# A change to a kernel

A Trainium2 kernel in raw Bass. Each change is traced through the code before it is run; then its result is given, and at the end why.

## The inputs

The reference program's inputs, by name, type and shape:

~~~text
L0_attn_a_hidden_states: float32 [2, 2048, 256]
L0_attn_a_Wq: float32 [256, 256]
L0_attn_a_Wk: float32 [256, 256]
L0_attn_a_Wv: float32 [256, 256]
L0_attn_a_Wc: float32 [256, 256]
L0_attn_a_terrace_mix: float32 [64]
L0_attn_a_index_decays: float32 [16, 64]
L0_attn_a_mega_decays: float32 [16]
L0_attn_b_w_gate: float32 [256, 4]
L0_attn_b_w_q: float32 [256, 128]
L0_attn_b_w_k: float32 [4, 256, 128]
L0_attn_b_w_v: float32 [4, 256, 256]
L0_attn_b_w_gk1: float32 [4, 256, 16]
L0_attn_b_w_gk2: float32 [4, 16, 128]
L0_attn_b_b_gk: float32 [4, 128]
L0_attn_b_w_ks: float32 [256, 128]
L0_attn_b_w_vs: float32 [256, 256]
L0_attn_b_w_gk1s: float32 [256, 16]
L0_attn_b_w_gk2s: float32 [16, 128]
L0_attn_b_b_gks: float32 [128]
L0_attn_b_w_g: float32 [256, 256]
L0_attn_b_w_o: float32 [256, 256]
L0_attn_b_norm_w: float32 [64]
L0_ffn_gate_w: float32 [16, 256]
L0_ffn_w_gate: float32 [16, 256, 128]
L0_ffn_w_up: float32 [16, 256, 128]
L0_ffn_w_down: float32 [16, 128, 256]
L0_ffn_ws_gate: float32 [256, 128]
L0_ffn_ws_up: float32 [256, 128]
L0_ffn_ws_down: float32 [128, 256]
~~~

## The kernel

This version passes the check below. Parts that the changes do not touch are left out, as marked.

~~~python
import numpy as np
import concourse.bass as bass
from concourse import mybir
from contextlib import ExitStack
F32 = mybir.dt.float32
BF16 = mybir.dt.bfloat16
U32 = mybir.dt.uint32
ALU = mybir.AluOpType
ACT = mybir.ActivationFunctionType
AX = mybir.AxisListType
ds = bass.ds
P = 128
B, L, D = 2, 2048, 256
T = B * L
# ... lines 15 to 28 left out
class Mem:
# ... lines 30 to 33 left out
    def sb(self, name, shape, dt=F32):
        return self.ctx.enter_context(self.nc.sbuf_tensor(self.tag + name, shape, dt))
    def ps(self, name, shape, dt=F32):
        return self.ctx.enter_context(self.nc.psum_tensor(self.tag + name, shape, dt))
    def sem(self, name):
        self.sems.append(self.nc.alloc_semaphore(self.tag + name))
        return self.sems[-1]
# ... lines 41 to 53 left out
def phase_project(nc, x, wq, wk, wv, q_parts, k_parts, q_full, k_tok, v_tok, terrace_mix, index_decays, mega_decays,
                  tw, eid, decay, stream, sq, sk, kh, vh, vs,
                  ident, identb, mask):
    with ExitStack() as ctx:
        m = Mem(nc, ctx, "pj_")
        G = 4
# ... lines 60 to 97 left out
        def _(sp):
# ... lines 99 to 112 left out
            for n in range(NS):
# ... lines 114 to 123 left out
                if n == NSB + 2:
                    slot = 0
                    for p, reps in enumerate(K_REPS):
# ... lines 127 to 133 left out
                for i, j in enumerate(ORDER):
# ... lines 135 to 377 left out
def phase_attend(nc, q_parts, k_parts, k_tok, v_tok, tw, eid, decay, sq, sk, kh, vh, vs, ident, identb, mask, Y, kv_dram, x, q_full, wc, kvc,
                 q0, x0, wc_s, own, state, keep):
    with ExitStack() as ctx:
# ... lines 381 to 391 left out
        def blocks(q):
            every = [(s, j, c0, w) for s, t in enumerate(QUADS[q]) for j, (c0, w) in enumerate(chunks(t))]
# ... lines 394 to 440 left out
        def _(sp):
            def load_qk(n):
# ... lines 443 to 449 left out
                for part, reps in enumerate(K_REPS):
# ... lines 451 to 577 left out
        def _(act):
# ... lines 579 to 590 left out
            def exps(g, k):
# ... lines 592 to 594 left out
                for i, (s, j, c0, w) in enumerate(units[q][k - 1]):
# ... lines 596 to 726 left out
        def _(pe):
# ... lines 728 to 748 left out
            def scores(g, k):
# ... lines 750 to 753 left out
                for i, (s, j, c0, w) in enumerate(units[q][k - 1]):
# ... lines 755 to 780 left out
            def values(g):
# ... lines 782 to 788 left out
                for s, t in enumerate(QUADS[q]):
# ... lines 790 to 800 left out
            def sums(g, s, parts):
# ... lines 802 to 811 left out
                for j, (c0, w) in enumerate(chunks(t)):
# ... lines 813 to 887 left out
def phase_merge(nc, x, q_full, Y, kvc, q0, x0, wc_s, kv_dram, own, state, keep, hx, K):
    with ExitStack() as ctx:
        m = Mem(nc, ctx, "mg_")
        G = 2
# ... lines 892 to 958 left out
        def _(act):
            for n in range(NS):
# ... lines 961 to 964 left out
                if n >= 7 and n % 2 and (n - 7) // 2 < K:
                    k = (n - 7) // 2
                    act.wait_ge(s_rstd, 4 * (k + 1))
                    for a in range(k * 4, (k + 1) * 4):
                        nc.scalar.activation(hx[:, a, 0:D], Y[:, a, :], ACT.Identity, bias=nbias[:, a:a + 1],
# ... lines 970 to 976 left out
                    dve.wait_ge(s_T, n - 1)
                nc.vector.scalar_tensor_tensor(y[:, n % 2, :], lin[n % 2][:, :], keep[:, 0:1],
                                               Y[:, n * G:(n + 1) * G, :].rearrange("p t d -> p (t d)"), ALU.mult,
                                               ALU.add).then_inc(s_y, 1)
            def add_rows(n):
                c, half = n // 2, n % 2
                if n >= 2 and half == 0:
                    dve.wait_ge(x_in[c], 16)
                dve.wait_ge(s_zmm, n + 1)
                nc.vector.tensor_tensor(Y[:, n * G:(n + 1) * G, :].rearrange("p t d -> p (t d)"),
                                        p_z[n % 2][:, :], residual(n).rearrange("p t d -> p (t d)"), ALU.add
                                        ).then_inc(s_z, 1)
            def stats_of(k):
                dve.wait_ge(s_z, 2 * k + 2)
                for a in range(k * 4, (k + 1) * 4):
                    nc.vector.bn_stats(stats[:, a, :], Y[:, a, :]).then_inc(s_stat, 1)
                dve.wait_ge(s_stat, (k + 1) * 4)
                for a in range(k * 4, (k + 1) * 4):
                    nc.vector.bn_aggr(mv[:, a, :], stats[:, a, :]).then_inc(s_var, 1)
            blend(0)
            blend(1)
            for n in range(NS):
                if n + 2 < NS:
                    blend(n + 2)
                add_rows(n)
                if n >= 2 and n % 2 == 0 and n // 2 - 1 < K:
                    stats_of(n // 2 - 1)
        @block.tensor
        def _(pe):
            def outputs(n):
                if n >= 2 and n % 2 == 0:
                    pe.wait_ge(q_in[n // 2], 16)
                if n >= 2:
                    pe.wait_ge(s_state, KC * (n - 1))
                    pe.wait_ge(s_y, n - 1)
                for t in range(G):
                    for j in range(KC):
                        for s in range(2):
                            ins = nc.tensor.matmul(lin[n % 2][s * SEG:(s + 1) * SEG, t * D + j * P:t * D + (j + 1) * P],
                                                   queries(n, j, t, s),
                                                   state[:, n % 2, j, 2 * t + s, :, :].rearrange("p h e -> p (h e)"),
                                                   start=True, stop=True)
                ins.then_inc(s_lin, 1)
            def turn(n):
                if n == 0:
                    pe.wait_ge(made, 2)
                pe.wait_ge(s_y, n + 1)
                if n >= 2:
                    pe.wait_ge(s_yT, n - 1)
                for k in range(KC):
                    for t in range(G):
                        ins = nc.tensor.transpose(p_T[n % 2][:, k, t * P:(t + 1) * P],
                                                  y[:, n % 2, t * D + k * P:t * D + (k + 1) * P], ident[:, :])
                ins.then_inc(s_T, 1)
            def project(n):
                pe.wait_ge(s_yT, n + 1)
                if n >= 2:
                    pe.wait_ge(s_z, n - 1)
                for t in range(G):
                    for k in range(KC):
                        ins = nc.tensor.matmul(p_z[n % 2][:, t * D:(t + 1) * D], yT[:, n % 2, k, t * P:(t + 1) * P],
                                               wc_s[:, k, :], start=(k == 0), stop=(k == KC - 1))
                ins.then_inc(s_zmm, 1)
            outputs(0)
            outputs(1)
            turn(0)
            for n in range(NS):
                if n + 2 < NS:
                    outputs(n + 2)
                if n + 1 < NS:
                    turn(n + 1)
                project(n)
NE, MH, TOPK = 16, 128, 2
ROUTE_SCALE = 2.5
MIN_SUM = 1e-20
NTT = T // P
REGION = T + P
HOME = NE * REGION
# ... lines 1055 to 1060 stand in the diff
        I32 = mybir.dt.int32
        G = 4
        W = G * P
        NS = T // W
        NB = 6
        SETS = ((1, 2), (2, 4), (4, NS)) if K == 1 else ((4, 6), (6, NS))
        LAST = len(SETS) - 1
        NY = 4
        TG = 2
        NTS = NTT // TG
        NYH, NYO = NTT * XW // (TG * TOPK * D), 4
        ident = m.sb("ident", [P, P])
        ones_h, ones = m.sb("ones_h", [P, P], BF16), m.sb("ones", [P, P])
        tri_h = m.sb("tri_h", [P, P], BF16)
        iota_e, iota_i = m.sb("iota_e", [P, NE]), m.sb("iota_i", [P, NE], I32)
        iota_p, iota_pi = m.sb("iota_p", [P, 1]), m.sb("iota_pi", [P, 1], I32)
        home = m.sb("home", [P, NE])
        tok_i = m.sb("tok_i", [P, NTT], I32)
        empty = m.sb("empty", [P, XW])
        gw = m.sb("gw", [P, KC, NE])
        wgu = m.sb("wgu", [P, KC, (NE + 1) * 2 * MH])
        wd = m.sb("wd", [P, (NE + 1) * D])
        slot = m.sb("slot", [P, NTT, TOPK], U32)
        stats, mv = m.sb("stats", [P, NTT, 6]), m.sb("mv", [P, NTT, 2])
        rstd, shift, nbias = m.sb("rstd", [P, NTT]), m.sb("shift", [P, NTT]), m.sb("nbias", [P, NTT])
        varied, half = m.sb("varied", [P, NTT]), m.sb("half", [P, NTT])
        hT = m.sb("hT", [P, 2, KC, W])
        ex, ex1, sc = m.sb("ex", [P, G, NE]), m.sb("ex1", [P, G, NE]), m.sb("sc", [P, G, NE])
        top, idx = m.sb("top", [P, G, 8]), m.sb("idx", [P, G, 8], U32)
        idx_f = m.sb("idx_f", [P, G, TOPK])
        tsum, tinv = m.sb("tsum", [P, G]), m.sb("tinv", [P, G])
        oh = m.sb("oh", [P, G, TOPK, NE])
        sel = m.sb("sel", [P, G, NE], BF16)
        here, run = m.sb("here", [P, NE]), m.sb("run", [P, 2, NE], BF16)
        rank, mine = m.sb("rank", [P, G, NE]), m.sb("mine", [P, G, TOPK, NE])
        slot_f = m.sb("slot_f", [P, G, TOPK])
        act_g, hid = m.sb("act_g", [P, W]), m.sb("hid", [P, W])
        cnt_i = m.sb("cnt_i", [P, NE], I32)
        pad_at = m.sb("pad_at", [P, NE], I32)
        tiles = m.sb("tiles", [P, 2, 2 * NE])
        before, step_at = m.sb("before", [P, NE]), m.sb("step_at", [P, NE])
        pe_j, row_j = m.sb("pe_j", [P, 1]), m.sb("row_j", [P, 1])
        spread = m.sb("spread", [P, 2, P])
        e_tab = m.sb("e_tab", [P, P])
        w_at, row_at = m.sb("w_at", [P, P], I32), m.sb("row_at", [P, P], I32)
        xg = m.sb("xg", [P, NB, XW])
        xT = m.sb("xT", [P, 2, KC, P])
        sg, hd = m.sb("sg", [P, 2, P]), m.sb("hd", [P, 2, P])
        hdT = m.sb("hdT", [P, 2, P])
        ysb = m.sb("ysb", [P, NY, D])
        dst = m.sb("dst", [P, NTILE, 1], U32)
        if x_out is None:
            blank = m.sb("blank", [P, BLANK, XW])
        else:
            yin = m.sb("yin", [P, NYO, TG, TOPK * D])
        bank = [m.ps(f"b{j}", [P, W]) for j in range(8)]
        p_T, p_l, p_c, p_g, p_u, p_d = bank[0:2], bank[2], bank[3], bank[4], bank[5], bank[6:8]
        made, gate_in, shared_in, gu_in, down_in, dummy_out = (
            m.sem(k) for k in ("made", "gate_in", "shared_in", "gu_in", "down_in", "dummy_out"))
        s_stat, s_var, s_rstd, s_hn = (m.sem(k) for k in ("stat", "var", "rstd", "hn"))
        s_T, s_hT, s_log, s_ex, s_chain = (m.sem(k) for k in ("T", "hT", "log", "ex", "chain"))
        s_top, s_e2, s_sel, s_run, s_cnt, s_slot = (m.sem(k) for k in ("top", "e2", "sel", "run", "cnt", "slot"))
        s_gu, s_act, s_hid, s_dn, s_acc, s_mine = (m.sem(k) for k in ("gu", "silu", "hid", "dn", "acc", "mine"))
        sent = m.sem("sent")
        s_n, s_tab, s_spread, s_pad = m.sem("n"), m.sem("tab"), m.sem("spread"), m.sem("pad")
        pad_out = [m.sem("pad_out0"), m.sem("pad_out1")]
        got = [m.sem(f"got{u}") for u in range(NB)]
        s_dst, s_xT, s_xTs, s_GU, s_sg, s_hd, s_hT2, s_hTs, s_D, s_y = (
            m.sem(k) for k in ("dst", "xT", "xTs", "GU", "sg", "hd", "hT2", "hTs", "D", "y"))
        y_sent = [m.sem(f"y_sent{u}") for u in range(NY)]
        y_in = [m.sem(f"y_in{u}") for u in range(NYH + NYO)]
        s_mix, stored, blanked, cleared = m.sem("mix"), m.sem("stored"), m.sem("blanked"), m.sem("cleared")
        block = ctx.enter_context(nc.Block())
        def tail_rows(i):
            u = i % (NYH + NYO)
            if u >= NYH:
                return yin[:, u - NYH, :, :]
            flat = hx[:, :, :].rearrange("p t n -> p (t n)")
            at = u * TG * TOPK * D
            return flat[:, at:at + TG * TOPK * D].rearrange("p (t d) -> p t d", t=TG)
        @block.sync
        def _(sp):
            sp.dma_start(gw[:, :, :], gate).then_inc(gate_in, 16)
            sp.dma_start(wgu[:, :, NE * D:(NE + 1) * D], w_gu[:, :, NE * D:(NE + 1) * D]).then_inc(shared_in, 16)
            sp.dma_start(wd[:, NE * D:(NE + 1) * D], w_down[:, NE * D:(NE + 1) * D]).then_inc(shared_in, 16)
            sp.dma_start(wgu[:, :, 0:NE * D], w_gu[:, :, 0:NE * D]).then_inc(gu_in, 16)
            sp.dma_start(wd[:, 0:NE * D], w_down[:, 0:NE * D]).then_inc(down_in, 16)
            sp.wait_ge(made, 10)
            sp.dma_start(xs[HOME:HOME + P, :], empty[:, :]).then_inc(dummy_out, 16)
            sp.wait_ge(s_pad, 1)
            for e in range(0, NE, 2):
                at = sp.value_load(pad_at[0:1, e:e + 1], min_val=0, max_val=HOME - P)
                sp.dma_start(xs[ds(at, P), :], empty[:, :]).then_inc(pad_out[0], 16)
            sp.wait_ge(s_tab, 11)
            sp.wait_ge(sent, 2 * NTT * 16)
            sp.wait_ge(dummy_out, 16)
            for u in range(2):
                sp.wait_ge(pad_out[u], NE // 2 * 16)
            for t in range(NTILE):
                at = sp.value_load(row_at[0:1, t:t + 1], min_val=0, max_val=HOME)
                if t >= NB:
                    sp.wait_ge(s_xT, t - NB + 1)
                    sp.wait_ge(s_dst, t - NB + 1)
                sp.dma_start(xg[:, t % NB, :], xs[ds(at, P), :]).then_inc(got[t % NB], 16)
                if x_out is None and t % 4 == 3 and t < 64:
                    c = t // 4
                    sp.wait_ge(blanked, 4)
                    sp.dma_start(memory_rows[c * P * BLANK:(c + 1) * P * BLANK, :].rearrange("(p r) n -> p r n", p=P),
                                 blank[:, :, :]).then_inc(cleared, 16)
            for u in range(NY):
                sp.wait_ge(y_sent[u], (NTILE - u + NY - 1) // NY * 16)
            if x_out is None:
                sp.wait_ge(cleared, 16 * 16)
                return
            for i in range(NTS):
                if i >= NYH + NYO:
                    sp.wait_ge(s_mix, (i - NYH - NYO + 1) * TG * TOPK)
                sp.dma_start(tail_rows(i), rows(yb, i * TG * P, TG)).then_inc(y_in[i % (NYH + NYO)], 16)
            sp.wait_ge(stored, NTS * 16)
        @block.gpsimd
        def _(pool):
            make_identity(pool, ident, made)
            pool.memset(half[:, :], -0.5).then_inc(made, 1)
            pool.iota(iota_i[:, :], pattern=[[1, NE]], base=0, channel_multiplier=0).then_inc(made, 1)
            pool.iota(iota_pi[:, :], pattern=[[0, 1]], base=0, channel_multiplier=1).then_inc(made, 1)
            pool.iota(tok_i[:, :], pattern=[[TOPK * P, NTT]], base=0, channel_multiplier=TOPK).then_inc(made, 1)
            pool.memset(ones[:, :], 1.0).then_inc(made, 1)
            pool.memset(tri_h[:, :], 1.0).then_inc(made, 1)
            pool.memset(empty[:, :], 0.0).then_inc(made, 1)
            pool.wait_ge(made, 9)
            pool.memset(empty[:, D:D + 1], float(2 * TOPK * T)).then_inc(made, 1)
            pool.memset(ones_h[:, :], 1.0).then_inc(made, 1)
            pool.affine_select(out=tri_h[:, :], in_=tri_h[:, :], compare_op=ALU.is_gt, fill=0.0, base=0,
                               pattern=[[1, P]], channel_multiplier=-1).then_inc(made, 1)
            pool.tensor_copy(iota_e[:, :], iota_i[:, :]).then_inc(made, 1)
            pool.tensor_copy(iota_p[:, :], iota_pi[:, :]).then_inc(made, 1)
            pool.tensor_copy(hx[:, :, D], tok_i[:, :]).then_inc(made, 1)
            pool.memset(run[:, 0, :], 0.0).then_inc(made, 1)
            pool.memset(tiles[:, :, :], 0.0).then_inc(made, 1)
            pool.wait_ge(made, 13)
            pool.tensor_scalar(home[:, :], iota_e[:, :], float(REGION), None, ALU.mult).then_inc(made, 1)
            pool.wait_ge(made, 18)
            def scale_of(k):
                a, z = SETS[k][0] * G, SETS[k][1] * G
                pool.wait_ge(s_var, z - K * G)
                pool.tensor_scalar(varied[:, a:z], mv[:, a:z, 1], LN_EPS, None, ALU.add).then_inc(s_rstd, 1)
                pool.wait_ge(s_rstd, 4 * k + 1)
                pool.tensor_tensor(rstd[:, a:z], varied[:, a:z], half[:, a:z], ALU.pow).then_inc(s_rstd, 1)
                pool.wait_ge(s_rstd, 4 * k + 2)
                pool.tensor_tensor(shift[:, a:z], mv[:, a:z, 0], rstd[:, a:z], ALU.mult).then_inc(s_rstd, 1)
                pool.wait_ge(s_rstd, 4 * k + 3)
                pool.tensor_scalar(nbias[:, a:z], shift[:, a:z], -1.0, None, ALU.mult).then_inc(s_rstd, 1)
            for k in range(LAST):
                scale_of(k)
            for n in range(NS):
                if n == 1:
                    scale_of(LAST)
                if n >= K:
# ... lines 1219 to 1228 stand in the diff
                pool.wait_ge(s_dst, t + 1)
                pool.wait_ge(s_y, t + 1)
                pool.indirect_dma_start(out=yb.rearrange("t (j d) -> (t j) d", j=TOPK),
                                        out_offset=bass.IndirectOffsetOnAxis(ap=dst[:, t, :], axis=0),
                                        in_=ysb[:, t % NY, :], in_offset=None, bounds_check=TOPK * T - 1,
                                        oob_is_err=False).then_inc(y_sent[t % NY], 16)
        @block.scalar
        def _(act):
            def front(n):
                act.wait_ge(s_rstd, 4 * (1 + sum(n >= z for _, z in SETS)))
                for t in range(G):
                    nc.scalar.activation(hx[:, n * G + t, 0:D], acc[:, n * G + t, :], ACT.Identity,
                                         bias=nbias[:, n * G + t:n * G + t + 1],
                                         scale=rstd[:, n * G + t:n * G + t + 1]).then_inc(s_hn, 1)
            def silu(n):
                act.wait_ge(s_gu, n + 1)
                if n:
                    act.wait_ge(s_hid, n)
                nc.scalar.activation(act_g[:, :], p_g[:, :], ACT.Silu).then_inc(s_act, 1)
            for n in range(NS):
                u = n % 2
                for k in range(KC):
                    act.wait_ge(s_T, n * KC + k + 1)
                    if k == 0 and n >= 2:
                        act.wait_ge(s_gu, n - 1)
                    nc.scalar.copy(hT[:, u, k, :], p_T[k][:, :]).then_inc(s_hT, 1)
                if n + 1 < NS and n + 1 >= K and n:
                    front(n + 1)
                if n:
                    silu(n - 1)
                act.wait_ge(s_log, n + 1)
                nc.scalar.activation(ex[:, :, :], p_l[:, 0:G * NE].rearrange("p (g e) -> p g e", g=G), ACT.Exp,
                                     scale=-1.0).then_inc(s_ex, 1)
                if n == 0 and K == 1:
                    front(1)
            silu(NS - 1)
            act.wait_ge(s_pad, 1)
            for e in range(1, NE, 2):
                at = act.value_load(pad_at[0:1, e:e + 1], min_val=0, max_val=HOME - P)
                act.dma_start(xs[ds(at, P), :], empty[:, :]).then_inc(pad_out[1], 16)
            for t in range(NTILE + 1):
                if t < NTILE:
                    act.wait_ge(s_xT, t + 1)
                    if t >= 2:
                        act.wait_ge(s_GU, t - 1)
                    nc.scalar.copy(xT[:, t % 2, :, :].rearrange("p k t -> p (k t)"), p_T[t % 2][:, 0:D]).then_inc(s_xTs, 1)
                if t >= 1:
                    act.wait_ge(s_GU, t)
                    if t >= 3:
                        act.wait_ge(s_hd, t - 2)
                    nc.scalar.activation(sg[:, (t - 1) % 2, :], bank[4 + (t - 1) % 2][:, 0:MH], ACT.Silu).then_inc(s_sg, 1)
            for i in range(NTS if x_out is not None else 0):
                act.wait_ge(s_mix, (i + 1) * TG * TOPK)
                act.dma_start(rows(x_out, i * TG * P, TG), acc[:, i * TG:(i + 1) * TG, :]).then_inc(stored, 16)
        @block.vector
        def _(dve):
            def stats_of(n):
                for a in range(n * G, (n + 1) * G):
                    nc.vector.bn_stats(stats[:, a, :], acc[:, a, :]).then_inc(s_stat, 1)
                dve.wait_ge(s_stat, (n + 1 - K) * G)
                for a in range(n * G, (n + 1) * G):
                    nc.vector.bn_aggr(mv[:, a, :], stats[:, a, :]).then_inc(s_var, 1)
            CH = 10
            def hidden(n):
                dve.wait_ge(s_act, n + 1)
                if n:
                    dve.wait_ge(s_dn, 2 * n)
                nc.vector.tensor_tensor(hid[:, :], act_g[:, :], p_u[:, :], ALU.mult).then_inc(s_hid, 1)
            def add_shared(n):
                for half in range(2):
                    dve.wait_ge(s_dn, 2 * n + half + 1)
                    at = n * G + half * G // 2
                    nc.vector.tensor_tensor(acc[:, at:at + G // 2, :].rearrange("p t d -> p (t d)"), p_d[half][:, :],
                                            acc[:, at:at + G // 2, :].rearrange("p t d -> p (t d)"), ALU.add
                                            ).then_inc(s_acc, 1)
            for n in range(K, SETS[LAST][0]):
                stats_of(n)
            dve.wait_ge(made, 18)
            for n in range(NS):
# ... lines 1308 to 1331 left out
                nc.vector.tensor_copy(hx[:, t0:t1, D + 1], idx_f[:, :, 1]).then_inc(s_e2, 1)
# ... lines 1333 to 1369 left out
            for i, reach in enumerate((1, 2, 4, 8)):
# ... lines 1371 to 1426 left out
        def _(pe):
            pe.wait_ge(made, 2)
            def turn(n):
# ... lines 1430 to 1433 left out
                for k in range(KC):
                    for t in range(G):
                        ins = nc.tensor.transpose(p_T[k][:, t * P:(t + 1) * P], hx[:, n * G + t, k * P:(k + 1) * P],
# ... lines 1437 to 1515 left out
                pe.wait_ge(s_xTs, t + 1)
                if t >= 2:
                    pe.wait_ge(s_hd, t - 1)
                for k in range(KC):
                    ins = nc.tensor.matmul(bank[4 + t % 2][:, 0:2 * MH], xT[:, t % 2, k, :], wgu[:, k, ds(at, D)],
                                           start=(k == 0), stop=(k == KC - 1))
                ins.then_inc(s_GU, 1)
            def turn_h(t):
                pe.wait_ge(s_hd, t + 1)
                if t >= 2:
                    pe.wait_ge(s_hTs, t - 1)
                nc.tensor.transpose(bank[2 + t % 2][:, 0:P], hd[:, t % 2, :], ident[:, :]).then_inc(s_hT2, 1)
            def down(t, at):
                pe.wait_ge(s_hTs, t + 1)
                if t >= 2:
                    pe.wait_ge(s_y, t - 1)
                nc.tensor.matmul(p_d[t % 2][:, 0:D], hdT[:, t % 2, :], wd[:, ds(at, D)], start=True, stop=True).then_inc(s_D, 1)
            pe.wait_ge(s_tab, 11)
            pe.wait_ge(gu_in, 16)
            pe.wait_ge(down_in, 16)
            pe.wait_ge(s_acc, 2 * NS)
            held = {}
            turn_x(0)
            turn_x(1)
            for t in range(NTILE + 2):
                if t < NTILE:
                    held[t] = pe.value_load(w_at[0:1, t:t + 1], min_val=0, max_val=(NE - 1) * D)
                    gate_up(t, held[t])
                if t + 2 < NTILE:
                    turn_x(t + 2)
                if 1 <= t <= NTILE:
                    turn_h(t - 1)
                if t >= 2:
                    down(t - 2, held.pop(t - 2))
NM, MS = 4, 5
GH, GK, GV = 4, 32, 64
LOW = 16
CAP = L // 2
GATE_NORM = 16.0
def phase_route(nc, acc, tw_f, yb, w_gate, gx, hT_dram, tw_dram, weights, w_gk1t, w_gk2, w12):
    with ExitStack() as ctx:
        m = Mem(nc, ctx, "rt_")
        I32 = mybir.dt.int32
        G = 4
        W = G * P
        NS = T // W
        NB = 5
        SETS = ((0, 1), (1, 3), (3, 5), (5, NS))
        ident = m.sb("ident", [P, P])
        ones_h, tri_h = m.sb("ones_h", [P, P], BF16), m.sb("tri_h", [P, P], BF16)
        iota_m, iota_i = m.sb("iota_m", [P, NM]), m.sb("iota_i", [P, NM], I32)
        home = m.sb("home", [P, B, NM])
        tok_i = m.sb("tok_i", [P, NTT], I32)
        half = m.sb("half", [P, NTT])
        gw = m.sb("gw", [P, KC, NM])
        yin = m.sb("yin", [P, NB, G, TOPK * D])
        hx = m.sb("hx", [P, NTT, XW])
        tw = m.sb("tw", [P, NTT, TOPK])
        slot = m.sb("slot", [P, NTT, TOPK], U32)
        stats, mv = m.sb("stats", [P, NTT, 6]), m.sb("mv", [P, NTT, 2])
        varied, rstd, shift, nbias = (m.sb(k, [P, NTT]) for k in ("varied", "rstd", "shift", "nbias"))
        hT = m.sb("hT", [P, 2, KC, W])
        mx, dist = m.sb("mx", [P, G]), m.sb("dist", [P, G, NM])
        ex, esum, einv = m.sb("ex", [P, G, NM]), m.sb("esum", [P, G]), m.sb("einv", [P, G])
        prob = m.sb("prob", [P, G, 8])
        top, idx, idx_f = m.sb("top", [P, G, 8]), m.sb("idx", [P, G, 8], U32), m.sb("idx_f", [P, G, TOPK])
        tsum, tinv, wts = m.sb("tsum", [P, G]), m.sb("tinv", [P, G]), m.sb("wts", [P, G, TOPK])
        oh = m.sb("oh", [P, G, TOPK, NM])
        sel = m.sb("sel", [P, G, NM], BF16)
        here, run = m.sb("here", [P, NM]), m.sb("run", [P, NS + 1, NM], BF16)
        over, rank = m.sb("over", [P, G, NM]), m.sb("rank", [P, G, NM])
        mine, slot_f = m.sb("mine", [P, G, TOPK, NM]), m.sb("slot_f", [P, G, TOPK])
        p_T = [m.ps(f"T{j}", [P, W]) for j in range(KC)]
        p_l, p_c = m.ps("l", [P, W]), m.ps("c", [P, W])
        made, gate_in, s_mix, kept_out = (m.sem(k) for k in ("made", "gate_in", "mix", "kept_out"))
        hT_out = [m.sem(f"hT_out{u}") for u in range(2)]
        y_in = [m.sem(f"y_in{u}") for u in range(NB)]
        first_in = [m.sem(f"first_in{t}") for t in range(G)]
        s_stat, s_var, s_rstd, s_hn = (m.sem(k) for k in ("stat", "var", "rstd", "hn"))
        s_T, s_hT, s_log, s_dist, s_ex, s_chain = (m.sem(k) for k in ("T", "hT", "log", "dist", "ex", "chain"))
        s_top, s_e2, s_sel, s_run, s_cnt, s_slot, s_tw = (m.sem(k) for k in ("top", "e2", "sel", "run", "cnt", "slot", "tw"))
        sent = m.sem("sent")
        w1t, w2 = m.sb("w1t", [LOW, MS, D]), m.sb("w2", [LOW, MS, P])
        low_in, weights_in, w12_mm, w12_in = (m.sem(k) for k in ("low_in", "weights_in", "w12_mm", "w12_in"))
        block = ctx.enter_context(nc.Block())
        def first_tile(n):
            return NTT - (n + 1) * G
        @block.sync
        def _(sp):
            def load(n):
                at = first_tile(n) * P
                if n == 0:
                    for t in range(G):
                        sp.dma_start(yin[:, 0, t, :], yb[at + t * P:at + (t + 1) * P, :]).then_inc(first_in[t], 16)
                    return
                if n >= NB:
                    sp.wait_ge(s_mix, (n - NB + 1) * G * TOPK)
                sp.dma_start(yin[:, n % NB, :, :], yb[at:at + W, :].rearrange("(t p) d -> p t d", p=P)
                             ).then_inc(y_in[n % NB], 16)
            load(0)
            sp.dma_start(gw[:, :, :], w_gate).then_inc(gate_in, 16)
            for n in range(1, NB):
                load(n)
            for n in range(NS):
                t0 = first_tile(n)
                if n + NB < NS:
                    load(n + NB)
                sp.wait_ge(s_hT, (n + 1) * KC)
                sp.dma_start(hT_dram[:, :, t0 * P:t0 * P + W].rearrange("k p t -> p k t"), hT[:, n % 2, :, :]
                             ).then_inc(hT_out[n % 2], 16)
                if n == 2:
                    sp.dma_start(w1t[:, :, :], w_gk1t).then_inc(low_in, 16)
                    sp.dma_start(w2[:, :, :], w_gk2).then_inc(low_in, 16)
                    for to, src in weights:
                        sp.dma_start(to, src).then_inc(weights_in, 16)
            sp.wait_ge(s_tw, 3 * NS)
            sp.dma_start(tw_dram, tw[:, :, :].rearrange("p t j -> p (t j)")).then_inc(kept_out, 16)
            for u in range(2):
                sp.wait_ge(hT_out[u], NS // 2 * 16)
            sp.wait_ge(kept_out, 16)
            sp.wait_ge(weights_in, len(weights) * 16)
            sp.wait_ge(sent, NTT * TOPK * 16)
        @block.gpsimd
        def _(pool):
            make_identity(pool, ident, made)
            pool.memset(half[:, :], -0.5).then_inc(made, 1)
            pool.iota(iota_i[:, :], pattern=[[1, NM]], base=0, channel_multiplier=0).then_inc(made, 1)
            pool.iota(tok_i[:, :], pattern=[[TOPK * P, NTT]], base=0, channel_multiplier=TOPK).then_inc(made, 1)
            pool.memset(tri_h[:, :], 1.0).then_inc(made, 1)
            pool.wait_ge(made, 6)
            pool.memset(ones_h[:, :], 1.0).then_inc(made, 1)
            pool.affine_select(out=tri_h[:, :], in_=tri_h[:, :], compare_op=ALU.is_ge, fill=0.0, base=0,
                               pattern=[[-1, P]], channel_multiplier=1).then_inc(made, 1)
            pool.tensor_copy(iota_m[:, :], iota_i[:, :]).then_inc(made, 1)
            pool.tensor_copy(hx[:, :, D], tok_i[:, :]).then_inc(made, 1)
            pool.memset(run[:, :, :], 0.0).then_inc(made, 1)
            pool.memset(prob[:, :, :], -1.0).then_inc(made, 1)
            pool.wait_ge(made, 9)
            for b in range(B):
                pool.tensor_scalar(home[:, b, :], iota_m[:, :], float(CAP), float((b * NM + 1) * CAP), ALU.mult, ALU.add
                                   ).then_inc(made, 1)
            pool.wait_ge(made, 14)
            def scale_of(k):
                a, z = SETS[k][0] * G, SETS[k][1] * G
                pool.wait_ge(s_var, z)
                pool.tensor_scalar(varied[:, a:z], mv[:, a:z, 1], LN_EPS, None, ALU.add).then_inc(s_rstd, 1)
                pool.wait_ge(s_rstd, 4 * k + 1)
                pool.tensor_tensor(rstd[:, a:z], varied[:, a:z], half[:, a:z], ALU.pow).then_inc(s_rstd, 1)
                pool.wait_ge(s_rstd, 4 * k + 2)
                pool.tensor_tensor(shift[:, a:z], mv[:, a:z, 0], rstd[:, a:z], ALU.mult).then_inc(s_rstd, 1)
                pool.wait_ge(s_rstd, 4 * k + 3)
                pool.tensor_scalar(nbias[:, a:z], shift[:, a:z], -1.0, None, ALU.mult).then_inc(s_rstd, 1)
            scale_of(0)
            scale_of(1)
            for n in range(NS):
                if n in (1, 3):
                    scale_of(n // 2 + 2)
# ... lines 1673 to 1682 stand in the diff
        @block.scalar
        def _(act):
            act.wait_ge(made, 14)
            def front(n):
                t0 = first_tile(n)
                act.wait_ge(s_rstd, 4 * (1 + sum(n >= z for _, z in SETS)))
                for t in range(G):
                    at = n * G + t
                    nc.scalar.activation(hx[:, t0 + t, 0:D], acc[:, t0 + t, :], ACT.Identity,
                                         bias=nbias[:, at:at + 1], scale=rstd[:, at:at + 1]).then_inc(s_hn, 1)
            def keep(n):
                u = n % 2
                for k in range(KC):
                    act.wait_ge(s_T, n * KC + k + 1)
                    if k == 0 and n >= 2:
                        act.wait_ge(s_log, n - 1)
                        act.wait_ge(hT_out[u], n // 2 * 16)
                    nc.scalar.copy(hT[:, u, k, :], p_T[k][:, :]).then_inc(s_hT, 1)
            front(0)
            keep(0)
            for n in range(NS):
                act.wait_ge(s_dist, n + 1)
                nc.scalar.activation(ex[:, :, :], dist[:, :, :], ACT.Exp).then_inc(s_ex, 1)
                for later in (1, 2) if n == 0 else (n + 2,):
                    if later < NS:
                        front(later)
                        keep(later)
            for e in range(MS):
                act.wait_ge(w12_mm, e + 1)
                nc.scalar.copy(w12[:, e, :, :].rearrange("p k n -> p (k n)"), p_T[e % 2][:, 0:KC * P]).then_inc(w12_in, 1)
        @block.vector
        def _(dve):
            dve.wait_ge(made, 14)
            def stats_of(n):
                u, t0 = n % NB, first_tile(n)
                if n:
                    dve.wait_ge(y_in[u], (n // NB + (u > 0)) * 16)
                for j in range(TOPK):
                    if j:
                        dve.wait_ge(s_mix, n * (G * TOPK) + G)
                    for t in range(G):
                        if n == 0 and j == 0:
                            dve.wait_ge(first_in[t], 16)
                        nc.vector.scalar_tensor_tensor(acc[:, t0 + t, :], yin[:, u, t, j * D:(j + 1) * D],
                                                       tw_f[:, t0 + t, j:j + 1], acc[:, t0 + t, :], ALU.mult, ALU.add
                                                       ).then_inc(s_mix, 1)
                dve.wait_ge(s_mix, (n + 1) * G * TOPK)
                for t in range(G):
                    nc.vector.bn_stats(stats[:, n * G + t, :], acc[:, t0 + t, :]).then_inc(s_stat, 1)
                dve.wait_ge(s_stat, (n + 1) * G)
                for t in range(G):
                    nc.vector.bn_aggr(mv[:, n * G + t, :], stats[:, n * G + t, :]).then_inc(s_var, 1)
            CH = 12
            AHEAD = ((3,), (4,), (5, 6), (7,))
            for n in range(SETS[1][1]):
                stats_of(n)
            for n in range(NS):
                t0, t1 = first_tile(n), first_tile(n) + G
                b = t0 * P // L
                dve.wait_ge(s_log, n + 1)
                logit = p_l[:, 0:G * NM].rearrange("p (g e) -> p g e", g=G)
                nc.vector.tensor_reduce(mx[:, :], logit, AX.X, ALU.max).then_inc(s_chain, 1)
                dve.wait_ge(s_chain, n * CH + 1)
                nc.vector.tensor_tensor(dist[:, :, :], logit, mx[:, :].unsqueeze(2).to_broadcast([P, G, NM]),
                                        ALU.subtract).then_inc(s_dist, 1)
                for later in AHEAD[n] if n < len(AHEAD) else ():
                    stats_of(later)
                dve.wait_ge(s_ex, n + 1)
                nc.vector.tensor_reduce(esum[:, :], ex[:, :, :], AX.X, ALU.add).then_inc(s_chain, 1)
                dve.wait_ge(s_chain, n * CH + 2)
                nc.vector.reciprocal(einv[:, :], esum[:, :]).then_inc(s_chain, 1)
                dve.wait_ge(s_chain, n * CH + 3)
                nc.vector.tensor_tensor(prob[:, :, 0:NM], ex[:, :, :], einv[:, :].unsqueeze(2).to_broadcast([P, G, NM]),
                                        ALU.mult).then_inc(s_chain, 1)
                dve.wait_ge(s_chain, n * CH + 4)
                for t in range(G):
                    nc.vector.max(top[:, t, :], prob[:, t, :]).then_inc(s_top, 1)
                dve.wait_ge(s_top, n * (2 * G) + G)
                for t in range(G):
                    nc.vector.max_index(idx[:, t, :], top[:, t, :], prob[:, t, :]).then_inc(s_top, 1)
                nc.vector.tensor_tensor(tsum[:, :], top[:, :, 0], top[:, :, 1], ALU.add).then_inc(s_chain, 1)
# ... lines 1764 to 1771 left out
                nc.vector.tensor_copy(hx[:, t0:t1, D + 1], idx_f[:, :, 1]).then_inc(s_e2, 1)
# ... lines 1773 to 1804 left out
        def _(pe):
            pe.wait_ge(made, 14)
            def turn(n):
# ... lines 1808 to 1810 left out
                for k in range(KC):
                    for t in range(G):
                        ins = nc.tensor.transpose(p_T[k][:, t * P:(t + 1) * P], hx[:, first_tile(n) + t, k * P:(k + 1) * P],
# ... lines 1814 to 1860 left out
def phase_gla(nc, gx, hT_dram, wq, wk, wv, w12, bg, yb, o_dram, ident, later, won, wo, nw):
    with ExitStack() as ctx:
        m = Mem(nc, ctx, "gl_")
        U = 4
# ... lines 1865 to 1874 left out
        LEVEL = {s: 1 + i for i, s in enumerate(BLOCKS)}
        FLOOR = -26.0 * GATE_NORM
        QSCALE = float(GK) ** -0.5
        NH = 3
        NY = 3
# ... lines 1880 to 1883 left out
        hx = m.sb("hx", [P, NH, U, XW])
# ... lines 1885 to 1936 left out
        def _(sp):
            def load(n):
# ... lines 1939 to 1942 left out
                for k in range(2):
                    sp.dma_start(hx[:, n % NH, 2 * k:2 * k + 2, :], gx_v[a % (B + 1), a // (B + 1)][:, 2 * k:2 * k + 2, :]
# ... lines 1945 to 1970 left out
        def _(pool):
# ... lines 1972 to 1983 left out
            for l, s in enumerate(MASKED + (0,)):
# ... lines 1985 to 2015 left out
            def decays(a):
                z = a % 2
                for i, s in enumerate(BLOCKS):
# ... lines 2019 to 2035 left out
            def send(q):
                a, p = q // 2, q % 2
                if not shared(a):
                    pool.wait_ge(s_y, q + 1)
                    pool.wait_ge(s_dst, own(a) + 1)
                    for v in range(2):
                        pool.indirect_dma_start(out=yb.rearrange("t (j d) -> (t j) d", j=TOPK),
                                                out_offset=bass.IndirectOffsetOnAxis(ap=dst[:, a, 2 * p + v, :], axis=0),
                                                in_=ysb[:, q % NY, v, :], in_offset=None, bounds_check=TOPK * T - 1,
                                                oob_is_err=False).then_inc(y_sent[q % NY], 16)
# ... lines 2046 to 2183 left out
        def _(dve):
            dve.wait_ge(made, 7)
            def targets(a):
# ... lines 2187 to 2190 left out
                nc.vector.tensor_tensor(flag[:, :, :], hx[:, n % NH, :, D + 1:D + 2], cvec[:, :, :], ALU.is_equal
                                        ).then_inc(s_flag, 1)
                dve.wait_ge(s_flag, n + 1)
                nc.vector.tensor_tensor(dst[:, a, :, :], hx[:, n % NH, :, D:D + 1], flag[:, :, :], ALU.add).then_inc(s_dst, 1)
# ... lines 2195 to 2255 left out
            def masks_of(i, p):
# ... lines 2257 to 2263 left out
                for j, s in enumerate((4, 8, 16)):
# ... lines 2265 to 2310 left out
        def _(pe):
# ... lines 2312 to 2316 left out
            def rows_T(a):
# ... lines 2318 to 2324 left out
                for j in range(2):
                    for k in range(KC):
                        for v in range(2):
                            ins = nc.tensor.transpose(GB[1 + j][:, (k * 2 + v) * P:(k * 2 + v + 1) * P],
                                                      hx[:, n % NH, 2 * j + v, k * P:(k + 1) * P], ident[:, :])
# ... lines 2330 to 2494 left out
def phase_final(nc, acc, hT_dram, o_dram, yb, ident, wg, won, tw, hT, hx):
    with ExitStack() as ctx:
        m = Mem(nc, ctx, "fn_")
        G = 4
# ... lines 2499 to 2564 left out
        def _(act):
# ... lines 2566 to 2591 left out
            for a in range(G):
                nc.scalar.activation(hx[:, a, 0:D], acc[:, a, :], ACT.Identity, bias=nbias[:, a:a + 1],
# ... lines 2594 to 2690 left out
def build(nc, a, ctx):
# ... lines 2692 to 2699 left out
    tw = whole(nc.sbuf_tensor("stream_tw", [P, NTT, TOPK], F32))
    with ExitStack() as shared:
# ... lines 2702 to 2725 left out
        tw_dram, o_dram = scratch("memory_weights", [P, NTT * TOPK]), scratch("o_shared", [T, D])
        hx = shared.enter_context(nc.sbuf_tensor("m1_rows", [P, NTT, XW], F32))
        phase_merge(nc, a["x"], q_full, Y, kvc, q0, x0, wc_s, kv_dram, own, state, keep, hx, 4)
        phase_moe(nc, Y, tw, a["f_gate"], a["f_wgu"], a["f_wd"], xs, yb, gx, None, "m1_", hx, 4)
    with ExitStack() as shared:
        def tile(name, shape):
            return shared.enter_context(nc.sbuf_tensor("ready_" + name, shape, F32))
        ident, wg, won = tile("ident", [P, P]), tile("wg", [P, KC, D]), tile("won", [P, KC, D])
        wo, nw = tile("wo", [P, KC, D]), tile("nw", [P, 1])
        tw_b, hT = tile("tw_b", [P, NTT, TOPK]), tile("hT", [P, 2, KC, 4 * P])
        with ExitStack() as kept:
            def early(name, shape):
                return kept.enter_context(nc.sbuf_tensor("ready_" + name, shape, F32))
# ... lines 2739 to 2748 left out
        hx = tile("rows", [P, NTT, XW])
        phase_final(nc, Y, hT_dram, o_dram, yb, ident, wg, won, tw_b, hT, hx)
        phase_moe(nc, Y, tw, a["f_gate"], a["f_wgu"], a["f_wd"], xs, yb, None, a["out"], "m2_", hx, 1)
def kernel(**inputs):
# ... lines 2753 to 2786 left out
    sent, aps = {}, {}
    for name, v in arrays.items():
        v = np.ascontiguousarray(v)
        sent["in_" + name] = v
        aps[name] = nc.dram_tensor("in_" + name, v.shape, mybir.dt.from_np(v.dtype), kind="ExternalInput").ap()
    aps["out"] = nc.dram_tensor("out", [T, D], F32, kind="ExternalOutput").ap()
    with ExitStack() as ctx:
        build(nc, aps, ctx)
    r = run_bass_kernel_spmd(nc, [sent], core_ids=[0])
    return r.results[0]["out"].reshape(B, L, D)
~~~

## The check

Each version is built for the chip and then run in the instruction-level simulator with its race detector on. The run must end, and the outputs must be finite and agree with the reference within bounds. A version can fail by a data race, a semaphore race, a deadlock, NaN or inf, wrong values, a read of memory that it has not written, or a refusal by the build. The simulator fills memory that was never written with NaN and refuses most reads of bytes that still belong to an earlier tile.

## Change 1, to the kernel above

~~~diff
--- before.py
+++ after.py
@@ -1055,6 +1055,7 @@
 XW = D + 2
 BLANK, FAR = 4, float(1 << 17)
 NTILE = (T * TOPK + NE * (P - 1)) // P
+AHEAD = 3
 def phase_moe(nc, acc, tw, gate, w_gu, w_down, xs, yb, memory_rows, x_out, tag, hx, K):
     with ExitStack() as ctx:
         m = Mem(nc, ctx, tag)
@@ -1219,10 +1220,10 @@
                     pool.wait_ge(s_hn, (n + 1 - K) * G)
                 pool.wait_ge(s_e2, n + 1)
                 pool.wait_ge(s_slot, n + 1)
-                if n:
-                    pool.wait_ge(sent, n * G * TOPK * 16)
                 for t in range(n * G, (n + 1) * G):
                     for j in range(TOPK):
+                        if t * TOPK + j >= AHEAD:
+                            pool.wait_ge(sent, (t * TOPK + j - AHEAD + 1) * 16)
                         pool.indirect_dma_start(out=xs, out_offset=bass.IndirectOffsetOnAxis(ap=slot[:, t, j:j + 1], axis=0),
                                                 in_=hx[:, t, :], in_offset=None).then_inc(sent, 16)
             for t in range(NTILE):
@@ -1673,10 +1674,11 @@
                 pool.wait_ge(s_hn, (n + 1) * G)
                 pool.wait_ge(s_e2, n + 1)
                 pool.wait_ge(s_slot, n + 1)
-                if n:
-                    pool.wait_ge(sent, n * G * TOPK * 16)
-                for t in range(first_tile(n), first_tile(n) + G):
+                for i, t in enumerate(range(first_tile(n), first_tile(n) + G)):
                     for j in range(TOPK):
+                        done = (n * G + i) * TOPK + j - AHEAD + 1
+                        if done > 0:
+                            pool.wait_ge(sent, done * 16)
                         pool.indirect_dma_start(out=gx, out_offset=bass.IndirectOffsetOnAxis(ap=slot[:, t, j:j + 1], axis=0),
                                                 in_=hx[:, t, :], in_offset=None, bounds_check=B * NM * CAP - 1,
                                                 oob_is_err=False).then_inc(sent, 16)
~~~

### Trace

1. The hunks, in order.
   - Hunk 1 adds the module constant `AHEAD = 3` before `phase_moe`.
   - Hunk 2 (`phase_moe`, pool queue) removes the per-group `if n: pool.wait_ge(sent, n * G * TOPK * 16)`. It adds a wait on `sent` before each scatter of `hx[:, t, :]` to `xs` through `slot[:, t, j:j + 1]`.
   - Hunk 3 (`phase_route`, pool queue) does the same for scatters into `gx`, counting with `i` because `t` follows `first_tile(n)`.
   - No tile, bank, shape or semaphore is added.

2. The name. `phase_route` also holds `AHEAD = ((3,), (4,), (5, 6), (7,))`; could the pool code pick up that tuple? The assignment sits beside `CH = 12` inside the vector function `_(dve)`, so it is local there. The pool function has no such local and reads the module integer 3. `AHEAD[n]` in the vector code still reads the tuple. The name is sound.

3. Counts in `phase_moe`. T = 4096 and P = 128, so NTT = 32, G = 4, TOPK = 2, NS = 8, with 64 scatters. Let m = `t * TOPK + j`.
   - m = 0, 1, 2: no wait.
   - m = 3: wait 16, three scatters issued, possible total 48.
   - m = 4: wait 32, four issued, possible total 64.
   - m = 32 (t = 16): wait 480, 32 issued, possible total 512.
   - m = 63: wait 976, 63 issued, possible total 1008.

   Every threshold lies below what has already been issued, so no wait needs its own or a later scatter. No deadlock comes from this.

4. Counts in `phase_route`. At n = 0, i = 1, j = 1, `done` = 3 - 3 + 1 = 1, so the wait is 16. At n = 4, i = 0, j = 0 it is 30, a wait for 480. At n = 7, i = 3, j = 1 it is 61, a wait for 976. The numbers match issue order although tiles run from the end. The arithmetic closes.

5. What did the removed wait order? At n = 1 it asked for 8 * 16 = 128 after exactly eight scatters, and the ninth came only behind it. At n = 7 it asked for 896 after exactly 56. Only the complete sum of everything issued could satisfy it, so the set of increments was unique.

6. Can the new wait be met by different increments? At m = 3 the value 16 is asked while scatters 0, 1 and 2 are all outstanding, each adding 16 to the one `sent`. Scatter 1 may supply 16 before scatter 0, or parts of all three may add up to it. The Trainium skill's DMA page says that up to 16 engines finish independently, that SWDGE posts a +1 from each, and that two in-flight DMAs sharing a semaphore let a wait for the earlier one pass on the later one's increments. Sharing the pool queue does not close this, since that page gives no order across engines. At m = 4, 32 can come from any mix of the outstanding scatters. The wait is ambiguous from m = 3 onward, and in `phase_route` likewise from `done` = 1.

7. Is the printed kernel otherwise built on such waits? Reused DMA slots have their own semaphores: `got[t % NB]`, `y_sent[t % NY]`, `first_in[t]`, `y_in[u]`. `pad_out[u]`, `stored`, `cleared` and `weights_in` are awaited at totals. The intermediate `pool.wait_ge(made, 13)` counts compute instructions on the pool, not DMA completions. The new use of `sent` is therefore different in kind.

8. Does the ambiguity damage data? Scatter sources are `hx[:, t, :]` and `slot[:, t, ...]`, both with NTT separate tiles, so no group overwrites an earlier group's source. Readiness still comes from `s_e2`, `s_slot` and `s_hn`. Consumers of `xs` wait for `2 * NTT * 16` = 1024, and the end of `phase_route` waits for `NTT * TOPK * 16` = 1024; both are complete totals. The old code also had eight scatters in flight, so three or fewer add no destination overlap. Wrong values or a data race do not follow.

9. Operands are unchanged and only waits are added on the pool queue, which already waited on `sent`. Legality and space close.

10. Forecast: counts, names and data order hold. The one fault is the partial threshold on a semaphore shared by up to three outstanding DMAs, met first at the fourth scatter of `phase_moe`. A detector that tracks which increments satisfy a wait should report a semaphore race there. What remains uncertain is whether it treats scatters from one queue as completing in order, which would let the version pass.

Verdict before the run: it fails with a semaphore race (chance of passing: 17 in 100).

### Result

The version failed with a semaphore race.

~~~text
SemaphoreRace: Pool (I-33512) waits for semaphore $127 m1_sent >= 16, which can be met by Pool (I-33503) (incremented it to 16) and also by Pool (I-33509) (incremented it to 48): on hardware the wait may pass after either.
~~~

## Trying a fix

Step 6 found this: `m1_sent >= 16` is the fourth scatter's wait, reachable through I-33503 (to 16) or I-33509 (to 48). `phase_route` repeats the slip. Each scatter in flight needs its own semaphore, awaited at its complete count; the totals awaited on `sp` must follow.

~~~diff
--- before.py
+++ after.py
@@ -1123,5 +1123,5 @@
         s_top, s_e2, s_sel, s_run, s_cnt, s_slot = (m.sem(k) for k in ("top", "e2", "sel", "run", "cnt", "slot"))
         s_gu, s_act, s_hid, s_dn, s_acc, s_mine = (m.sem(k) for k in ("gu", "silu", "hid", "dn", "acc", "mine"))
-        sent = m.sem("sent")
+        sent = [m.sem(f"sent{u}") for u in range(AHEAD)]
         s_n, s_tab, s_spread, s_pad = m.sem("n"), m.sem("tab"), m.sem("spread"), m.sem("pad")
         pad_out = [m.sem("pad_out0"), m.sem("pad_out1")]
@@ -1154,5 +1154,6 @@
                 sp.dma_start(xs[ds(at, P), :], empty[:, :]).then_inc(pad_out[0], 16)
             sp.wait_ge(s_tab, 11)
-            sp.wait_ge(sent, 2 * NTT * 16)
+            for u in range(AHEAD):
+                sp.wait_ge(sent[u], (NTT * TOPK - u + AHEAD - 1) // AHEAD * 16)
             sp.wait_ge(dummy_out, 16)
             for u in range(2):
@@ -1223,8 +1224,9 @@
                 for t in range(n * G, (n + 1) * G):
                     for j in range(TOPK):
-                        if t * TOPK + j >= AHEAD:
-                            pool.wait_ge(sent, (t * TOPK + j - AHEAD + 1) * 16)
+                        k = t * TOPK + j
+                        if k >= AHEAD:
+                            pool.wait_ge(sent[k % AHEAD], k // AHEAD * 16)
                         pool.indirect_dma_start(out=xs, out_offset=bass.IndirectOffsetOnAxis(ap=slot[:, t, j:j + 1], axis=0),
-                                                in_=hx[:, t, :], in_offset=None).then_inc(sent, 16)
+                                                in_=hx[:, t, :], in_offset=None).then_inc(sent[k % AHEAD], 16)
             for t in range(NTILE):
                 pool.wait_ge(s_dst, t + 1)
@@ -1596,5 +1598,5 @@
         s_T, s_hT, s_log, s_dist, s_ex, s_chain = (m.sem(k) for k in ("T", "hT", "log", "dist", "ex", "chain"))
         s_top, s_e2, s_sel, s_run, s_cnt, s_slot, s_tw = (m.sem(k) for k in ("top", "e2", "sel", "run", "cnt", "slot", "tw"))
-        sent = m.sem("sent")
+        sent = [m.sem(f"sent{u}") for u in range(AHEAD)]
         w1t, w2 = m.sb("w1t", [LOW, MS, D]), m.sb("w2", [LOW, MS, P])
         low_in, weights_in, w12_mm, w12_in = (m.sem(k) for k in ("low_in", "weights_in", "w12_mm", "w12_in"))
@@ -1636,5 +1638,6 @@
             sp.wait_ge(kept_out, 16)
             sp.wait_ge(weights_in, len(weights) * 16)
-            sp.wait_ge(sent, NTT * TOPK * 16)
+            for u in range(AHEAD):
+                sp.wait_ge(sent[u], (NTT * TOPK - u + AHEAD - 1) // AHEAD * 16)
         @block.gpsimd
         def _(pool):
@@ -1677,10 +1680,10 @@
                 for i, t in enumerate(range(first_tile(n), first_tile(n) + G)):
                     for j in range(TOPK):
-                        done = (n * G + i) * TOPK + j - AHEAD + 1
-                        if done > 0:
-                            pool.wait_ge(sent, done * 16)
+                        k = (n * G + i) * TOPK + j
+                        if k >= AHEAD:
+                            pool.wait_ge(sent[k % AHEAD], k // AHEAD * 16)
                         pool.indirect_dma_start(out=gx, out_offset=bass.IndirectOffsetOnAxis(ap=slot[:, t, j:j + 1], axis=0),
                                                 in_=hx[:, t, :], in_offset=None, bounds_check=B * NM * CAP - 1,
-                                                oob_is_err=False).then_inc(sent, 16)
+                                                oob_is_err=False).then_inc(sent[k % AHEAD], 16)
         @block.scalar
         def _(act):
~~~

Scatter k waits for scatter k - 3 on the same semaphore, at everything issued there, so no other increment can meet the wait. The 64 scatters split into 22, 21 and 21, and `sp` awaits 352, 336 and 336 before `xs` is read or `phase_route` ends. Each phase takes two more semaphores, which likely fit. The remaining risk is a left-out line that uses `sent` as one semaphore. Chance of passing: 93 in 100.

The patched version passed the check.

The run confirms that one semaphore for each scatter in flight cures the fault with the throttle kept; the patched version was not run on a chip. Scatter k now waits for scatter k - 3 itself, so a later one that finishes first cannot release it. The forecast's risk of a left-out use of `sent` did not show. Both phases were patched together, so the run proves neither hunk alone. No other printed place needs the same mend.

## Why change 1 failed

The rule comes from the Trainium skill's DMA page: the engines of a DMA finish independently, so DMAs in flight on one semaphore fill each other's count. The passing kernel was protected by `if n: pool.wait_ge(sent, n * G * TOPK * 16)`, which asked for everything issued so far.

On a chip the failing version's throttle would be looser than intended. The printed lines show no data harm (not run).

The trace in hindsight. The forecast of the trace was right, and step 6 decided it.

Step 8 is false where it says "three or fewer add no destination overlap". The 16 may be made of parts of scatters 0, 1 and 2, so scatter 3 can start with all three unfinished, and four are in flight. Before scatter 4 the 32 can likewise leave four unfinished, so "up to three outstanding DMAs" in step 10 is false for the same reason. Its comparison with the old code also misses that the eight scatters in flight there were always of one group, while now the last scatters of one group can overlap the first of the next. Step 8's finding of no wrong data rests on the separate source tiles, on the full waits for 1024, and on scatters that write different rows. The rows come from `slot`, which left-out lines compute; the patched version allows the same overlap between groups and passed.

Step 9's "only waits are added" is not exact, since hunks 2 and 3 also remove the group wait; its finding on legality and space holds. The result settles step 10's doubt: the checker does not take scatters of one queue as completing in order. The patched version keeps that queue and passes with each wait at the whole count issued on its semaphore.

To carry over. When a wait is on a semaphore shared by several DMAs, and some of them may still be outstanding when it passes, compare its threshold with the total that may have been issued on that semaphore by then. A threshold below that total is safe only if the increments it leaves out are ordered after the ones it counts, for example because a wait for the counted DMAs stands before the later ones are issued. Otherwise it names no particular DMA, and issue from one queue does not supply that order.
